# A change to a kernel

A Trainium2 kernel in raw Bass. Each change is traced through the code before it is run; then its result is given, and at the end why.

## The inputs

From the reference program:

~~~python
kernel_name = 'mk_macaron_d1_jaxref_r8_67ffb7'
~~~

The reference program's inputs, by name, type and shape:

~~~text
L0_attn_x: float32 [8, 256, 128]
L0_attn_W_in: float32 [128, 512]
L0_attn_conv_w: float32 [256, 1, 4]
L0_attn_conv_b: float32 [256]
L0_attn_A_log: float32 [16]
L0_attn_D: float32 [256]
L0_attn_W_x: float32 [256, 96]
L0_attn_W_dt: float32 [64, 256]
L0_attn_b_dt: float32 [256]
L0_attn_W_out: float32 [256, 128]
L0_ffn_ln1_g: float32 [128]
L0_ffn_ln1_b: float32 [128]
L0_ffn_attn_w: float32 [128, 128]
L0_ffn_ln2_g: float32 [128]
L0_ffn_ln2_b: float32 [128]
L0_ffn_gate_w: float32 [8, 128]
L0_ffn_gate_proj: float32 [8, 512, 128]
L0_ffn_up_proj: float32 [8, 512, 128]
L0_ffn_down_proj: float32 [8, 128, 512]
~~~

## The kernel

This version passes the check below. Parts that the changes do not touch are left out, as marked.

~~~python
from contextlib import ExitStack
import concourse.bass as bass
from concourse import mybir
ALU = mybir.AluOpType
ACT = mybir.ActivationFunctionType
F32 = mybir.dt.float32
BF16 = mybir.dt.bfloat16
U32 = mybir.dt.uint32
P = 128
D = 128
NT = 16
GT = 4
NG = NT // GT
GW = GT * P
NE = 8
FI = 512
NI = FI // P
DI = 256
NH = DI // P
NB = 8
L = 256
GB = GW // L
NS = 16
# ... lines 24 to 30 stand in the diff
    with ctx:
        def sb(name, shape, dt=F32):
            return ctx.enter_context(nc.sbuf_tensor(name, shape, dt))
        def sem(name):
            return ctx.enter_context(nc.semaphore(name))
        bank = ctx.enter_context(nc.psum_tensor("bank", [P, 8, 512], F32))
        x = sb("x", [P, NT, D])
        normed = sb("normed", [P, NT, D])
        x0 = sb("x0", [P, NT, D])
        hid = sb("hid", [P, NT, D])
        aT = sb("aT", [P, NT * P])
        tT = sb("tT", [P, NT * P])
        gate_w = sb("gate_w", [P, NE, FI])
        up_w = sb("up_w", [P, NE, FI])
        down_w = sb("down_w", [P, NE, NI, D])
        attn_w = sb("attn_w", [P, D])
        router_w = sb("router_w", [P, NE])
        ln_cols = sb("ln_cols", [P, 4])
        ident = sb("ident", [P, P])
        iota8 = sb("iota8", [P, NE])
        eps = sb("eps", [P, 1])
        stats = sb("stats", [P, NT, 6])
        mv = sb("mv", [P, NT, 2])
        std = sb("std", [P, NT])
        rstd = sb("rstd", [P, NT])
        logits = sb("logits", [P, NT, NE])
        top = sb("top", [P, NT, 8])
        topi = sb("topi", [P, NT, 8], U32)
        topf = sb("topf", [P, NT, 2])
# ... lines 60 to 68 stand in the diff
        w_in = sb("w_in", [P, 2 * DI])
        conv_w = sb("conv_w", [P, NH, KC])
        cols = sb("cols", [P, 3, NH])
        w_dtlr = sb("w_dtlr", [P, NH, DR])
        w_bc = sb("w_bc", [P, NH, 3 * 2 * NS])
        w_dt = sb("w_dt", [DR, DI])
        w_out = sb("w_out", [P, NH, D])
        a_col = sb("a_col", [P, NS])
        u_raw = sb("u_raw", [P, NH, NB, L + KC - 1])
        dt = u_raw[:].rearrange("p h b l -> p (h b l)")[:, 0:NH * NB * L].rearrange("p (h b l) -> p h b l", h=NH, b=NB)
# ... lines 79 to 85 stand in the diff
        sel = sb("sel", [96, 2 * NS, P], BF16)
        sp_relu, sp_tmp = sg, act
        sp_exp = aT[:, 0:2 * GW].rearrange("p (s n) -> p s n", s=2)
        sp_ln = aT[:, 2 * GW:4 * GW].rearrange("p (s n) -> p s n", s=2)
        yg = aT[:, 0:NH * GW].rearrange("p (s n) -> p s n", s=NH)
        def scan_buffer(t):
            return t[:].rearrange("p a b -> p (a b)").rearrange("p (s n) -> p s n", s=2)
        decay = scan_buffer(normed)
# ... lines 94 to 99 stand in the diff
        dve_step = sem("dve_step"); act_step = sem("act_step")
        var_ready = sem("var_ready"); std_ready = sem("std_ready"); normed_ready = sem("normed_ready")
# ... lines 102 to 116 stand in the diff
        block = ctx.enter_context(nc.Block())
        LN_RUNS = 2 + 2 + 1 + 2
        FFN_LN = [[0, 1, 2], [4, 5, 6]]
        MAMBA_LN = 3
        TURN = {1: 0, 2: 1, 3: 2, 5: 3, 6: 4}
        @block.sync
        def _(sp):
            sp.dma_start(x[:], a["x"].rearrange("(t p) d -> p t d", p=P)).then_inc(x_in, 16)
            sp.dma_start(ln_cols[:], a["ln_cols"]).then_inc(small_in, 16)
            sp.dma_start(attn_w[:], a["attn_w"]).then_inc(small_in, 16)
            sp.dma_start(router_w[:], a["router_w"]).then_inc(small_in, 16)
            sp.dma_start(gate_w[:], a["gate_w"]).then_inc(big_in, 16)
            sp.dma_start(up_w[:], a["up_w"]).then_inc(big_in, 16)
            sp.dma_start(down_w[:], a["down_w"]).then_inc(big_in, 16)
            sp.dma_start(w_in[:], a["w_in"]).then_inc(mamba_in, 16)
            sp.dma_start(conv_w[:], a["conv_w"]).then_inc(mamba_in, 16)
            sp.dma_start(cols[:], a["cols"]).then_inc(mamba_in, 16)
            sp.dma_start(w_dtlr[:], a["w_dtlr"]).then_inc(mamba_in, 16)
            sp.dma_start(w_bc[:], a["w_bc"]).then_inc(mamba_in, 16)
# ... lines 136 to 145 stand in the diff
            g.memset(ident[:], 0.0).then_inc(pool_step, 1)
            g.memset(sel[:], 0.0).then_inc(pool_step, 1)
# ... lines 148 to 154 stand in the diff
                ins = g.affine_select(out=sel[:], in_=sel[:], compare_op=ALU.not_equal, fill=1.0, base=-32 * part,
# ... lines 156 to 181 stand in the diff
                e, l, r, t = sp_exp[:, s, :], sp_ln[:, s, :], sp_relu[:, s, :], sp_tmp[:, s, :]
                d = dt[:, h, GB * gq:GB * (gq + 1), :].rearrange("p b l -> p (b l)")
                uq = u[:, h, GB * gq:GB * (gq + 1), :].rearrange("p b l -> p (b l)")
                pool.wait_ge(sp_ready, q + 1)
                for ins in (lambda: g.tensor_scalar(t, e, 1.0, 1.0, ALU.add, ALU.subtract),
                            lambda: g.tensor_tensor(t, e, t, ALU.subtract),
                            lambda: g.tensor_tensor(t, t, l, ALU.add),
                            lambda: g.tensor_tensor(d, t, r, ALU.add)):
                    ins().then_inc(pool_step, 1)
# ... lines 191 to 197 stand in the diff
            def std_of(k):
                eng.wait_ge(var_ready, k + 1)
                s.activation(std[:], mv[:, :, 1], ACT.Sqrt, bias=eps[:, 0:1]).then_inc(std_ready, 1)
            def turned_out(k, dst, scale, bias):
                for g in range(NG):
                    n = NG * TURN[k] + g
                    eng.wait_ge(turned, n + 1)
                    s.activation(dst[:, bass.ts(g, GW)], bank[:, n % 2, :], ACT.Identity, bias=bias, scale=scale)\
                        .then_inc(turned_used, 1)
            def ffn(r):
                base = STEPS * r
                std_of(FFN_LN[r][0])
                std_of(FFN_LN[r][1])
                turned_out(FFN_LN[r][1], aT, ln_cols[:, 0:1], ln_cols[:, 1:2])
                std_of(FFN_LN[r][2])
                turned_out(FFN_LN[r][2], tT, ln_cols[:, 2:3], ln_cols[:, 3:4])
                eng.wait_ge(gap_ready, r + 1)
                s.activation(ew[:], gap[:], ACT.Exp).then_inc(ew_ready, 1)
                def silu(n, p):
                    eng.wait_ge(gu_ready, n + 1)
                    eng.wait_ge(mul_done, n + 1)
                    s.activation(sg[:, p, :], bank[:, p, :], ACT.Silu).then_inc(silu_done, 1)
                def evac(n, p):
# ... lines 221 to 240 stand in the diff
            eng.wait_ge(mamba_in, MAMBA_LOADS)
            for g in range(NG):
                eng.wait_ge(uz_ready, g + 1)
                for h in range(NH):
                    s.activation(u_raw[:, h, GB * g:GB * (g + 1), KC - 1:],
                                 bank[:, 4 + h, :].rearrange("p (b l) -> p b l", l=L), ACT.Copy)
                    s.activation(u[:, h, GB * g:GB * (g + 1), :].rearrange("p b l -> p (b l)"), bank[:, 4 + h, :],
                                 ACT.Identity, bias=cols[:, 0, h:h + 1], scale=conv_w[:, h, KC - 1:KC])
                for h in range(NH):
                    ins = s.activation(zs[:, h, bass.ts(g, GW)], bank[:, 6 + h, :], ACT.Silu)
                ins.then_inc(uz_used, 1)
            for h in range(NH):
                eng.wait_ge(conv_done, h + 1)
                uh = u[:, h, :, :].rearrange("p b l -> p (b l)")
                s.activation(uh, uh, ACT.Silu).then_inc(u_ready, 1)
            s.activation(a_col[:], a_col[:], ACT.Exp).then_inc(act_step, 1)
            eng.wait_ge(act_step, 1)
            s.activation(a_col[:], a_col[:], ACT.Copy, scale=-1.0).then_inc(act_step, 1)
            for g in range(NG):
                eng.wait_ge(bcx_ready, g + 1)
                s.activation(dtlr[:, bass.ts(g, GW)], bank[0:DR, g % 2, :], ACT.Copy).then_inc(dtlr_ready, 1)
            for q in range(NG * NH):
                h = q % NH
                p = q % 2
                eng.wait_ge(dtx_ready, q + 1)
                if q >= 2:
                    eng.wait_ge(dt_ready, q - 1)
                x_in_bank = bank[:, 4 + q % 4, :]
                s.activation(sp_exp[:, p, :], x_in_bank, ACT.Abs, bias=cols[:, 2, h:h + 1]).then_inc(act_step, 1)
                s.activation(sp_relu[:, p, :], x_in_bank, ACT.Relu, bias=cols[:, 2, h:h + 1]).then_inc(dtx_used, 1)
                eng.wait_ge(act_step, 2 * q + 3)
                s.activation(sp_exp[:, p, :], sp_exp[:, p, :], ACT.Exp, scale=-1.0).then_inc(act_step, 1)
                eng.wait_ge(act_step, 2 * q + 4)
                s.activation(sp_ln[:, p, :], sp_exp[:, p, :], ACT.Ln, bias=1.0).then_inc(sp_ready, 1)
            eng.wait_ge(zero_ready, 1)
            eng.wait_ge(dt_ready, NG * NH)
            eng.sem_inc(decay_ready, AHEAD)
            decay_v = decay.rearrange("p s (h b l) -> p s h b l", h=NH, b=GB)
            with eng.Fori(0, NG) as c:
                for n in range(NS):
                    m = c * NS + n
                    eng.wait_ge(scan_done, m + 1)
                    eng.sem_inc(decay_begun, 1)
                    for h in range(NH):
                        ins = s.activation(decay_v[:, n % 2, h, :, 1:L], dt[:, h, bass.ts(c, GB), 1:L],
                                           ACT.Exp, scale=a_col[:, n:n + 1])
# ... lines 287 to 289 left out
        def _(pe):
            t = nc.tensor
            def turn_group(k, g):
                n = NG * TURN[k] + g
                pe.wait_ge(normed_ready, n + 1)
                if n >= 2:
                    pe.wait_ge(turned_used, n - 1)
                for i in range(GT):
                    ins = t.transpose(bank[:, n % 2, bass.ts(i, P)], normed[:, GT * g + i, :], ident[:])
                ins.then_inc(turned, 1)
            def ffn(r):
                base = STEPS * r
                k1, k2 = FFN_LN[r][1:]
                for g in range(NG):
                    turn_group(k1, g)
                    n = NG * r + g
                    pe.wait_ge(turned_used, NG * TURN[k1] + g + 1)
                    if n >= 2:
                        pe.wait_ge(attn_used, n - 1)
                    for i in range(GT):
                        ins = t.matmul(bank[:, 2 + g % 2, bass.ts(i, P)], aT[:, bass.ts(GT * g + i, P)], attn_w[:],
                                       start=True, stop=True)
                    ins.then_inc(attn_ready, 1)
                for g in range(NG):
                    turn_group(k2, g)
                    pe.wait_ge(turned_used, NG * TURN[k2] + g + 1)
                    for i in range(GT):
                        j = GT * g + i
# ... lines 318 to 370 stand in the diff
            ffn(0)
            for g in range(NG):
                turn_group(MAMBA_LN, g)
            pe.wait_ge(mamba_in, MAMBA_LOADS)
            for g in range(NG):
                pe.wait_ge(turned_used, NG * TURN[MAMBA_LN] + g + 1)
                if g == 0:
                    pe.wait_ge(x_ready, 1)
                else:
                    pe.wait_ge(uz_used, g)
                for q in range(2 * NH):
                    ins = t.matmul(bank[:, 4 + q, :], w_in[:, bass.ts(q, P)], aT[:, bass.ts(g, GW)], start=True, stop=True)
                ins.then_inc(uz_ready, 1)
            pe.wait_ge(u_ready, NH)
            for g in range(NG):
# ... lines 386 to 388 left out
                for h in range(NH):
                    t.matmul(bank[0:DR, g % 2, :], w_dtlr[:, h, :], u[:, h, GB * g:GB * (g + 1), :].rearrange("p b l -> p (b l)"),
                             start=(h == 0), stop=(h == NH - 1))
                for h in range(NH):
                    ins = t.matmul(bank[0:96, 2 + g % 2, :], w_bc[:, h, :], u[:, h, GB * g:GB * (g + 1), :].rearrange("p b l -> p (b l)"),
                                   start=(h == 0), stop=(h == NH - 1))
                ins.then_inc(bcx_ready, 1)
            pe.wait_ge(uz_used, NG)
            for q in range(NG * NH):
# ... lines 398 to 400 left out
                t.matmul(bank[:, 4 + q % 4, :], w_dt[:, bass.ts(q % NH, P)], dtlr[:, bass.ts(q // NH, GW)],
                         start=True, stop=True).then_inc(dtx_ready, 1)
            pe.wait_ge(bc_split, NG)
            pe.wait_ge(dtx_used, NG * NH)
            pe.sem_inc(bc_ready, AHEAD)
            pe.sem_inc(y_added, AHEAD)
            with pe.Fori(0, NG) as c:
                def spread(n):
                    m = c * NS + n
                    pe.wait_ge(read_done, m + 1)
                    t.matmul(bank[:, n % 2, :], sel[:, n, :], bc_hi[:, bass.ts(c, GW)], start=True, stop=True)
                    t.matmul(bank[:, 2 + n % 2, :], sel[:, NS + n, :], bc_hi[:, bass.ts(c, GW)], start=True, stop=True)\
# ... lines 413 to 415 left out
                for n in range(NS):
                    m = c * NS + n
                    pe.wait_ge(read_done, m + 1 + AHEAD)
                    if n == 0:
                        pe.wait_ge(y_used, c + 1)
                    for h in range(NH):
                        ins = t.matmul(bank[:, 4 + h, :], ident[:], read[:, n % 2, bass.ts(h, GW)],
# ... lines 423 to 427 left out
                for i in range(GT):
                    for h in range(NH):
                        ins = t.matmul(bank[:, 6, bass.ts(i, P)], yg[:, h, bass.ts(i, P)], w_out[:, h, :],
# ... lines 431 to 434 left out
        def _(dve):
            v = nc.vector
            count = [0]
            def settle(ins):
                count[0] += 1
                ins.then_inc(dve_step, 1)
                dve.wait_ge(dve_step, count[0])
            def layer_norm(k, src, dst):
                for j in range(NT):
                    ins = v.bn_stats(stats[:, j, :], src[:, j, :])
                settle(ins)
# ... lines 446 to 449 left out
                settle(v.reciprocal(rstd[:], std[:]))
                for j in range(NT):
                    ins = v.tensor_scalar(dst[:, j, :], src[:, j, :], mv[:, j, 0:1], rstd[:, j:j + 1],
                                          ALU.subtract, ALU.mult)
                    if k in TURN and j % GT == GT - 1:
                        ins.then_inc(normed_ready, 1)
                if k not in TURN:
                    settle(ins)
            def ffn(r):
                base = STEPS * r
                k0, k1, k2 = FFN_LN[r]
                layer_norm(k0, x, x0)
                layer_norm(k1, x0, normed)
                for g in range(NG):
                    dve.wait_ge(attn_ready, NG * r + g + 1)
                    ins = v.tensor_tensor(hid[:, GT * g:GT * (g + 1), :],
                                          bank[:, 2 + g % 2, :].rearrange("p (t d) -> p t d", d=D),
                                          x0[:, GT * g:GT * (g + 1), :], ALU.add)
                    ins.then_inc(attn_used, 1)
                dve.wait_ge(attn_used, NG * (r + 1))
                layer_norm(k2, hid, normed)
                dve.wait_ge(logits_ready, r + 1)
                settle(v.tensor_copy(logits[:].rearrange("p t e -> p (t e)"), bank[:, 7, 0:NT * NE]))
                for j in range(NT):
                    ins = v.max(top[:, j, :], logits[:, j, :])
                settle(ins)
                v.tensor_tensor(gap[:], top[:, :, 1], top[:, :, 0], ALU.subtract).then_inc(gap_ready, 1)
                for j in range(NT):
                    ins = v.max_index(topi[:, j, :], top[:, j, :], logits[:, j, :])
                settle(ins)
                settle(v.tensor_copy(topf[:], topi[:, :, 0:2]))
                dve.wait_ge(ew_ready, r + 1)
                settle(v.tensor_scalar(w[:, 1, :], ew[:], 1.0, None, ALU.add))
# ... lines 483 to 520 stand in the diff
            dve.wait_ge(uz_used, NG)
            for h in range(NH):
                for k in range(KC - 1):
                    ins = v.scalar_tensor_tensor(out=u[:, h, :, :], in0=u_raw[:, h, :, k:k + L], scalar=conv_w[:, h, k:k + 1],
                                                 in1=u[:, h, :, :], op0=ALU.mult, op1=ALU.add)
                    if k < KC - 2:
                        settle(ins)
                ins.then_inc(conv_done, 1)
            for g in range(NG):
                hi = bc_hi[:, bass.ts(g, GW)]
                src = bank[0:96, 2 + g % 2, :]
                dve.wait_ge(bcx_ready, g + 1)
                settle(v.tensor_copy(hi, src))
                settle(v.tensor_tensor(bc_r1, src, hi, ALU.subtract))
                settle(v.tensor_copy(bc_mid[:], bc_r1))
                settle(v.tensor_tensor(bc_r2, bc_r1, bc_mid[:], ALU.subtract))
                v.tensor_copy(hi[32:64, :], bc_mid[32:64, :])
                v.tensor_copy(hi[64:96, :], bc_r2[64:96, :]).then_inc(bc_split, 1)
            dve.wait_ge(dt_ready, NG * NH)
            dve.sem_inc(scan_done, AHEAD)
            dve.sem_inc(read_done, AHEAD)
            dve.sem_inc(y_used, 1)
            wide = [P, NH, GW]
            with dve.Fori(0, NG) as c:
                def drive_of(n):
                    m = c * NS + n
                    dve.wait_ge(bc_ready, m + 1 + AHEAD)
                    v.tensor_tensor(drive[:, n % 2, :].rearrange("p (h t) -> p h t", h=NH), dtu[:, :, bass.ts(c, GW)],
                                    bank[:, n % 2, :].unsqueeze(1).to_broadcast(wide), ALU.mult).then_inc(drive_done, 1)
                drive_of(0)
                for n in range(NS):
                    m = c * NS + n
                    dve.wait_ge(decay_ready, m + 1 + AHEAD)
                    dve.wait_ge(drive_done, m + 1)
                    v.tensor_tensor_scan(out=state[:, n % 2, :], data0=decay[:, n % 2, :], data1=drive[:, n % 2, :],
                                         initial=0.0, op0=ALU.mult, op1=ALU.add).then_inc(scan_done, 1)
                    if n + 1 < NS:
                        drive_of(n + 1)
                    dve.wait_ge(scan_done, m + 1 + AHEAD)
                    dve.wait_ge(y_added, m + 1)
                    v.tensor_tensor(read[:, n % 2, :].rearrange("p (h t) -> p h t", h=NH),
                                    state[:, n % 2, :].rearrange("p (h t) -> p h t", h=NH),
                                    bank[:, 2 + n % 2, :].unsqueeze(1).to_broadcast(wide), ALU.mult).then_inc(read_done, 1)
                dve.wait_ge(y_added, c * NS + (NS + AHEAD))
                for h in range(NH):
                    uc = u[:, h, bass.ts(c, GB), :].rearrange("p b l -> p (b l)")
                    ins = v.scalar_tensor_tensor(out=yg[:, h, :], in0=uc, scalar=cols[:, 1, h:h + 1],
                                                 in1=bank[:, 4 + h, :], op0=ALU.mult, op1=ALU.add)
                ins.then_inc(y_used, 1)
                dve.wait_ge(y_used, c + 2)
                v.tensor_tensor(yg, yg, zs[:, :, bass.ts(c, GW)], ALU.mult).then_inc(yg_ready, 1)
                dve.wait_ge(proj_ready, c + 1)
                xc = x[:, bass.ts(c, GT), :].rearrange("p t d -> p (t d)")
                v.tensor_tensor(xc, bank[:, 6, :], xc, ALU.add).then_inc(x_added, 1)
            dve.wait_ge(x_added, NG)
            dve.sem_inc(x_ready, 1)
            ffn(1)
def kernel(**inputs):
# ... lines 579 to 581 left out
    def of(name):
        return np.asarray(inputs["L0_" + name])
    wx = of("attn_W_x").reshape(NH, P, DR + 2 * NS).transpose(1, 0, 2)
    arrays = {
        "x": of("attn_x").reshape(NT * P, D),
        "ln_cols": np.stack([of("ffn_ln1_g"), of("ffn_ln1_b"), of("ffn_ln2_g"), of("ffn_ln2_b")], axis=1),
        "attn_w": of("ffn_attn_w").T,
        "router_w": of("ffn_gate_w").T,
        "gate_w": of("ffn_gate_proj").transpose(2, 0, 1),
        "up_w": of("ffn_up_proj").transpose(2, 0, 1),
        "down_w": of("ffn_down_proj").reshape(NE, D, NI, P).transpose(3, 0, 2, 1),
        "w_in": of("attn_W_in"),
        "conv_w": of("attn_conv_w").reshape(NH, P, KC).transpose(1, 0, 2),
        "cols": np.stack([of("attn_conv_b"), of("attn_D"), of("attn_b_dt")]).reshape(3, NH, P).transpose(2, 0, 1),
        "w_dtlr": wx[:, :, 0:DR],
        "w_bc": np.concatenate([wx[:, :, DR:]] * 3, axis=2),
        "w_dt": of("attn_W_dt"),
        "w_out": of("attn_W_out").reshape(NH, P, D).transpose(1, 0, 2),
        "A_log": of("attn_A_log"),
# ... lines 601 to 603 left out
    aps = {k[3:]: nc.dram_tensor(k, v.shape, mybir.dt.from_np(v.dtype), kind="ExternalInput").ap()
           for k, v in arrays.items()}
    out = nc.dram_tensor("out", (NT * P, D), F32, kind="ExternalOutput").ap()
    macaron(nc, aps, out)
    r = run_bass_kernel_spmd(nc, [arrays], core_ids=[0])
    return r.results[0]["out"].reshape(NB, L, D)
~~~

## The check

Each version is built for the chip and then run in the instruction-level simulator with its race detector on. The run must end, and the outputs must be finite and agree with the reference within bounds. A version can fail by a data race, a semaphore race, a deadlock, NaN or inf, wrong values, a read of memory that it has not written, or a refusal by the build. The simulator fills memory that was never written with NaN and refuses most reads of bytes that still belong to an earlier tile. The race detector takes semaphore waits and drains, with what follows from them, as order. Queue order serves between TensorE's matmuls and transposes, except in the row-tile case below; on another engine it does not order a compute instruction's write after an earlier compute instruction's read, whatever the distance. It also counts as data races, when nothing orders them, two engines on one PSUM bank and 32-partition quadrant, reads included; two matmuls from different row tiles of one tiling mode into one bank and quadrant; and two Pool instructions in which different Q7 cores both read or both write the same 16 partitions, the cores being counted from each operand's start partition. A wait on an engine's compute instruction covers its earlier compute instructions. Most reads of SBUF or PSUM bytes last written under another tensor's name are refused, padding included.

## Change 1, to the kernel above

~~~diff
--- before.py
+++ after.py
@@ -24,7 +24,11 @@
 DR = 64
 KC = 4
 EPS = 1e-5
-STEPS = NT * NE
+TOPK = 2
+NA = TOPK * NT
+RING = 4
+STEPS = -(-((TOPK * NT * P - NE) // P + NE) // RING) * RING
+NOWHERE = TOPK * NT * P
 AHEAD = 2
 def macaron(nc, a, out):
     ctx = ExitStack()
@@ -60,9 +64,34 @@
         gap = sb("gap", [P, NT])
         ew = sb("ew", [P, NT])
         w = sb("w", [P, 2, NT])
-        pick = sb("pick", [P, NT, NE])
-        comb = sb("comb", [P, NT, NE])
+        rows = sb("rows", [P, RING, D])
         tile = sb("tile", [P, 2, P])
+        y_row = sb("y_row", [P, RING, D])
+        upper = sb("upper", [P, P])
+        ones = sb("ones", [P, P])
+        iota_lane = sb("iota_lane", [P, P])
+        lane = sb("lane", [P, 1])
+        hot = sb("hot", [P, TOPK, NT, NE])
+        both = sb("both", [P, NT, NE])
+        tot = sb("tot", [P, NE, NT])
+        incl = sb("incl", [P, NE, NT])
+        keep = sb("keep", [P, NE, NT])
+        over = sb("over", [P, NE, NT])
+        e_tiles = sb("e_tiles", [P, NE])
+        e_end = sb("e_end", [P, NE])
+        e_base = sb("e_base", [P, NE])
+        slot = sb("slot", [P, NA])
+        slot_i = sb("slot_i", [P, 3, NA], U32)
+        slot_f = sb("slot_f", [P, 2, NA])
+        found = sb("found", [P, 3, STEPS])
+        dest_f = sb("dest_f", [P, STEPS])
+        dest = sb("dest", [P, STEPS], U32)
+        source = sb("source", [P, STEPS], U32)
+        dest_now = sb("dest_now", [P, RING], U32)
+        source_now = sb("source_now", [P, RING], U32)
+        past = sb("past", [P, STEPS, NE])
+        expert_f = sb("expert_f", [P, STEPS])
+        expert = sb("expert", [P, STEPS], mybir.dt.int32)
         sg = sb("sg", [P, 2, FI])
         act = sb("act", [P, 2, FI])
         actT = sb("actT", [P, 2, FI])
@@ -79,7 +108,10 @@
         u = sb("u", [P, NH, NB, L])
         zs = sb("zs", [P, NH, NT * P])
         dtu = sb("dtu", [P, NH, NT * P])
-        dtlr = sb("dtlr", [DR, NT * P])
+        dtlr = tT[0:DR, :]
+        hots = dtu[:].rearrange("p h n -> p (h n)").bitcast(BF16)
+        low_hot = hots[:, 0:NA * P].rearrange("p (c n) -> p c n", c=NA)
+        high_hot = hots[:, NA * P:NA * (P + 3 * STEPS)].rearrange("p (c a n) -> p c a n", c=NA, a=3)
         bc_hi = sb("bc_hi", [96, NT * P], BF16)
         bc_mid = sb("bc_mid", [96, GW], BF16)
         bc_r1, bc_r2 = actT[0:96, 0, :], actT[0:96, 1, :]
@@ -94,6 +126,15 @@
         drive = scan_buffer(x0)
         state = scan_buffer(hid)
         read = tT[:].rearrange("p (s n) -> p s n", s=2)
+        t_rows = nc.dram_tensor("t_rows", [NT * P, D], F32, kind="Internal").ap()
+        y_rows = nc.dram_tensor("y_rows", [TOPK * NT * P, D], F32, kind="Internal").ap()
+        t_out = sem("t_out")
+        gathered = [sem(f"gathered{b}") for b in range(RING)]
+        y_sent = [sem(f"y_sent{b}") for b in range(RING)]
+        y_back = [sem(f"y_back{g}") for g in range(NG)]
+        both_ready = sem("both_ready"); ranks_ready = sem("ranks_ready"); hot_ready = sem("hot_ready")
+        found_ready = sem("found_ready"); plan_ready = sem("plan_ready")
+        in_turned = sem("in_turned"); in_taken = sem("in_taken"); y_taken = sem("y_taken")
         x_in = sem("x_in"); small_in = sem("small_in"); big_in = sem("big_in"); mamba_in = sem("mamba_in")
         out_sent = sem("out_sent")
         consts = sem("consts"); pool_step = sem("pool_step")
@@ -102,15 +143,15 @@
         turned = sem("turned"); turned_used = sem("turned_used")
         attn_ready = sem("attn_ready"); attn_used = sem("attn_used")
         logits_ready = sem("logits_ready"); gap_ready = sem("gap_ready"); ew_ready = sem("ew_ready")
-        tile_ready = sem("tile_ready"); gu_ready = sem("gu_ready"); silu_done = sem("silu_done")
+        gu_ready = sem("gu_ready"); silu_done = sem("silu_done")
         mul_done = sem("mul_done"); turn_done = sem("turn_done"); evac_done = sem("evac_done")
-        down_done = sem("down_done"); acc_done = sem("acc_done")
+        down_done = sem("down_done")
         x_ready = sem("x_ready")
         uz_ready = sem("uz_ready"); uz_used = sem("uz_used")
         conv_done = sem("conv_done"); u_ready = sem("u_ready")
         bcx_ready = sem("bcx_ready"); bc_split = sem("bc_split"); dtlr_ready = sem("dtlr_ready")
         dtx_ready = sem("dtx_ready"); dtx_used = sem("dtx_used"); sp_ready = sem("sp_ready"); x_added = sem("x_added")
-        dt_ready = sem("dt_ready"); zero_ready = sem("zero_ready"); decay_begun = sem("decay_begun")
+        dt_ready = sem("dt_ready"); wait_carrier = sem("wait_carrier"); zero_ready = sem("zero_ready"); index_ready = sem("index_ready"); decay_begun = sem("decay_begun")
         bc_ready = sem("bc_ready"); decay_ready = sem("decay_ready"); drive_done = sem("drive_done")
         scan_done = sem("scan_done"); read_done = sem("read_done"); y_added = sem("y_added")
         yg_ready = sem("yg_ready"); y_used = sem("y_used"); proj_ready = sem("proj_ready")
@@ -136,10 +177,20 @@
             sp.dma_start(w_dt[:], a["w_dt"]).then_inc(mamba_in, 16)
             sp.dma_start(w_out[:], a["w_out"]).then_inc(mamba_in, 16)
             sp.dma_start(a_col[:], a["A_log"].partition_broadcast(P)).then_inc(mamba_in, 16)
+            for r in range(2):
+                sp.wait_ge(normed_ready, NG * (TURN[FFN_LN[r][2]] + 1))
+                sp.dma_start(t_rows.rearrange("(t p) d -> p t d", p=P), normed[:]).then_inc(t_out, 16)
+                for b in range(RING):
+                    sp.wait_ge(y_sent[b], 16 + 16 * (r + 1) * STEPS // RING)
+                y_view = y_rows.rearrange("(k g t p) d -> g k p t d", k=TOPK, g=NG, p=P)
+                for g in range(NG):
+                    for k, dst in ((0, normed), (1, x0)):
+                        sp.dma_start(dst[:, GT * g:GT * (g + 1), :], y_view[g, k]).then_inc(y_back[g], 16)
             sp.wait_ge(x_ready, 3)
             sp.dma_start(out.rearrange("(t p) d -> p t d", p=P), x[:]).then_inc(out_sent, 16)
             sp.wait_ge(out_sent, 16)
         MAMBA_LOADS = 16 * 8
+        CONSTS = 10
         @block.gpsimd
         def _(pool):
             g = nc.gpsimd
@@ -148,7 +199,15 @@
             g.memset(eps[:], EPS).then_inc(consts, 1)
             g.iota(iota8[:], [[1, NE]], base=0, channel_multiplier=0, allow_small_or_imprecise_dtypes=True).then_inc(consts, 1)
             g.memset(u_raw[:, :, :, 0:KC - 1], 0.0).then_inc(consts, 1)
-            pool.wait_ge(pool_step, 2)
+            g.memset(ones[:], 1.0).then_inc(consts, 1)
+            g.memset(upper[:], 1.0).then_inc(pool_step, 1)
+            g.memset(keep[:], 1.0).then_inc(pool_step, 1)
+            g.iota(iota_lane[:], [[1, P]], base=0, channel_multiplier=0, allow_small_or_imprecise_dtypes=True).then_inc(consts, 1)
+            g.iota(lane[:], [[0, 1]], base=0, channel_multiplier=1, allow_small_or_imprecise_dtypes=True).then_inc(consts, 1)
+            pool.wait_ge(pool_step, 4)
+            g.memset(keep[:, :, 0:1], 0.0).then_inc(consts, 1)
+            g.affine_select(out=upper[:], in_=upper[:], compare_op=ALU.is_gt, fill=0.0, base=0,
+                            pattern=[[1, P]], channel_multiplier=-1).then_inc(consts, 1)
             g.affine_select(out=ident[:], in_=ident[:], compare_op=ALU.not_equal, fill=1.0, base=0,
                             pattern=[[-1, P]], channel_multiplier=1).then_inc(consts, 1)
             for part in range(3):
@@ -156,26 +215,48 @@
                                       pattern=[[-1, 2 * NS], [0, P]], channel_multiplier=1)
                 if part < 2:
                     ins.then_inc(pool_step, 1)
-                    pool.wait_ge(pool_step, 3 + part)
+                    pool.wait_ge(pool_step, 5 + part)
                 else:
                     ins.then_inc(consts, 1)
-            def token_tiles(r):
+            def gather_and_scatter(r):
                 base = STEPS * r
-                def copy(t, parity, free):
-                    if free is not None:
-                        pool.wait_ge(gu_ready, free)
-                    g.tensor_copy(tile[:, parity, :], tT[:, bass.ts(t, P)]).then_inc(tile_ready, 1)
-                pool.wait_ge(turned_used, NG * (TURN[FFN_LN[r][2]] + 1))
-                for t in range(2):
-                    copy(t, t, base - NE * (2 - t) + NE if r else None)
-                with pool.Fori(1, NT // 2) as tt:
-                    for k in range(2):
-                        copy(2 * tt + k, k, (2 * tt + k) * NE + (base - NE))
-            token_tiles(0)
+                def gather(b):
+                    g.indirect_dma_start(out=rows[:, b, :], out_offset=None, in_=t_rows,
+                                         in_offset=bass.IndirectOffsetOnAxis(ap=source_now[:, b:b + 1], axis=0),
+                                         bounds_check=NT * P - 1, oob_is_err=False).then_inc(gathered[b], 16)
+                def scatter(n, b):
+                    pool.wait_ge(y_taken, n + (base + 2))
+                    pool.sem_inc(wait_carrier, 1)
+                    g.indirect_dma_start(out=y_rows, out_offset=bass.IndirectOffsetOnAxis(ap=dest_now[:, b:b + 1], axis=0),
+                                         in_=y_row[:, b, :], in_offset=None,
+                                         bounds_check=NOWHERE - 1, oob_is_err=False).then_inc(y_sent[b], 16)
+                def index(of, now, n, b):
+                    g.tensor_copy(now[:, b:b + 1], of[:, bass.ds(n, 1)]).then_inc(index_ready, 1)
+                pool.wait_ge(plan_ready, r + 1)
+                pool.wait_ge(t_out, 16 * (r + 1))
+                for b in range(RING):
+                    index(source, source_now, b, b)
+                    pool.wait_ge(index_ready, 2 * base + b + 1)
+                    gather(b)
+                with pool.Fori(0, STEPS // RING - 1) as q:
+                    for b in range(RING):
+                        n = q * RING + b
+                        index(source, source_now, n + RING, b)
+                        index(dest, dest_now, n, b)
+                        pool.wait_ge(index_ready, n * 2 + (2 * base + RING + 2))
+                        pool.wait_ge(in_turned, n + (base + 1))
+                        pool.sem_inc(wait_carrier, 1)
+                        gather(b)
+                        scatter(n, b)
+                for b in range(RING):
+                    n = STEPS - RING + b
+                    index(dest, dest_now, n, b)
+                    pool.wait_ge(index_ready, 2 * base + STEPS + n + 1)
+                    scatter(n, b)
+            gather_and_scatter(0)
             pool.wait_ge(turned, NG * (TURN[MAMBA_LN] + 1))
             g.memset(decay.rearrange("p s (b l) -> p s b l", l=L)[:, :, :, 0:1], 0.0).then_inc(zero_ready, 1)
-            steps = 2
-            steps = 4
+            steps = 6
             for q in range(NG * NH):
                 gq, h = q // NH, q % NH
                 s = q % 2
@@ -191,7 +272,7 @@
                     steps += 1
                     pool.wait_ge(pool_step, steps)
                 g.tensor_tensor(dtu[:, h, bass.ts(gq, GW)], d, uq, ALU.mult).then_inc(dt_ready, 1)
-            token_tiles(1)
+            gather_and_scatter(1)
         @block.scalar
         def _(eng):
             s = nc.scalar
@@ -221,20 +302,30 @@
                     eng.wait_ge(turn_done, n + 1 + AHEAD)
                     eng.wait_ge(down_done, n + 1)
                     s.activation(actT[:, p, :], bank[:, 4 + p, :], ACT.Copy).then_inc(evac_done, 1)
+                def take_in(n, p):
+                    eng.wait_ge(in_turned, n + 1)
+                    s.activation(tile[:, p, :], bank[:, 7, 0:P], ACT.Identity, bias=ln_cols[:, 3:4], scale=ln_cols[:, 2:3])\
+                        .then_inc(in_taken, 1)
+                def step(n, k, ahead=2):
+                    if ahead > 0:
+                        silu(n + 1, (k + 1) % 2)
+                    if ahead > 1:
+                        take_in(n + 2, k % 2)
+                    evac(n, k % 2)
+                take_in(base, 0)
+                take_in(base + 1, 1)
                 silu(base, 0)
-                with eng.Fori(0, NT - 1) as j:
-                    for k in range(NE):
-                        silu(j * NE + (base + k + 1), (k + 1) % 2)
-                        evac(j * NE + (base + k), k % 2)
-                for k in range(NE):
-                    n = base + STEPS - NE + k
-                    if k < NE - 1:
-                        silu(n + 1, (k + 1) % 2)
-                    evac(n, k % 2)
-            eng.wait_ge(consts, 5)
+                step(base, 0)
+                with eng.Fori(0, STEPS // RING - 1) as q:
+                    for k in range(1, RING + 1):
+                        step(q * RING + (base + k), k)
+                for k in range(1, RING):
+                    step(base + STEPS - RING + k, k, RING - 1 - k)
+            eng.wait_ge(consts, CONSTS)
             eng.wait_ge(small_in, 16 * 3)
             eng.sem_inc(silu_done, AHEAD)
             eng.sem_inc(evac_done, AHEAD)
+            eng.sem_inc(in_taken, 1)
             ffn(0)
             std_of(MAMBA_LN)
             turned_out(MAMBA_LN, aT, 1.0, 0.0)
@@ -318,53 +409,67 @@
                         ins = t.matmul(bank[:, 7, bass.ts(j, NE)], tT[:, bass.ts(j, P)], router_w[:],
                                        start=True, stop=True)
                 ins.then_inc(logits_ready, 1)
-                pe.wait_ge(gap_ready, r + 1)
-                def gate_up(n, p, e, q):
-                    if e == 0:
-                        pe.wait_ge(tile_ready, q)
+                pe.wait_ge(both_ready, r + 1)
+                pe_flat = both[:].rearrange("p t e -> p (t e)")
+                t.matmul(bank[:, 6, 0:NT * NE], upper[:], pe_flat, start=True, stop=True)
+                t.matmul(bank[:, 6, 128:128 + NT * NE], ones[:], pe_flat, start=True, stop=True).then_inc(ranks_ready, 1)
+                pe.wait_ge(hot_ready, r + 1)
+                for c in range(NA):
+                    ins = t.matmul(bank[:, 7, 0:3 * STEPS], low_hot[:, c, :],
+                                   high_hot[:, c, :, :].rearrange("p a n -> p (a n)"), start=(c == 0), stop=(c == NA - 1))
+                ins.then_inc(found_ready, 1)
+                def turn_in(n, k, turn):
+                    pe.wait_ge(gathered[k % RING], turn)
+                    pe.wait_ge(in_taken, n + 1)
+                    t.transpose(bank[:, 7, 0:P], rows[:, k % RING, :], ident[:]).then_inc(in_turned, 1)
+                def gate_up(n, k, m):
+                    e = pe.value_load(expert[0:1, bass.ds(m, 1)], min_val=0, max_val=NE - 1)
+                    pe.wait_ge(in_taken, n + 1 + 1)
                     pe.wait_ge(silu_done, n + 1)
                     pe.wait_ge(mul_done, n + 1)
-                    t.matmul(bank[:, p, :], tile[:, q_parity(q), :], gate_w[:, e, :], start=True, stop=True)
-                    t.matmul(bank[:, 2 + p, :], tile[:, q_parity(q), :], up_w[:, e, :], start=True, stop=True)\
-                        .then_inc(gu_ready, 1)
-                parity_of = {}
-                def q_parity(q):
-                    return parity_of["now"]
+                    t.matmul(bank[:, k % 2, :], tile[:, k % 2, :], gate_w[:, bass.ds(e, 1), :].rearrange("p a n -> p (a n)"),
+                             start=True, stop=True)
+                    t.matmul(bank[:, 2 + k % 2, :], tile[:, k % 2, :], up_w[:, bass.ds(e, 1), :].rearrange("p a n -> p (a n)"),
+                             start=True, stop=True).then_inc(gu_ready, 1)
                 def turn(n, p):
                     pe.wait_ge(mul_done, n + 1 + AHEAD)
                     pe.wait_ge(evac_done, n + 1)
                     for i in range(NI):
                         ins = t.transpose(bank[:, 4 + p, bass.ts(i, P)], act[:, p, bass.ts(i, P)], ident[:])
                     ins.then_inc(turn_done, 1)
-                def down(n, p, e):
+                def down(n, p, m):
+                    e = pe.value_load(expert[0:1, bass.ds(m, 1)], min_val=0, max_val=NE - 1)
                     pe.wait_ge(evac_done, n + 1 + AHEAD)
-                    pe.wait_ge(acc_done, n + 1)
+                    pe.wait_ge(y_taken, n + 1)
                     for i in range(NI):
-                        ins = t.matmul(bank[:, 6 + p, 0:D], actT[:, p, bass.ts(i, P)], down_w[:, e, i, :],
+                        ins = t.matmul(bank[:, 6, 0:D], actT[:, p, bass.ts(i, P)],
+                                       down_w[:, bass.ds(e, 1), i, :].rearrange("p a n -> p (a n)"),
                                        start=(i == 0), stop=(i == NI - 1))
                     ins.then_inc(down_done, 1)
-                def step(n, k, tiles, first=False, last=False):
-                    k1 = k + 1
-                    if not last:
-                        parity_of["now"] = (k1 // NE) % 2
-                        gate_up(n + 1, k1 % 2, k1 % NE, tiles(k1 // NE))
+                def step(m, k, turns, ahead=2, first=False):
+                    n = m + base
+                    if ahead > 0:
+                        gate_up(n + 1, k + 1, m + 1)
                     turn(n, k % 2)
+                    if ahead > 1:
+                        turn_in(n + 2, k + 2, turns((k + 2) // RING))
                     if not first:
-                        down(n - 1, (k - 1) % 2, (k - 1) % NE)
+                        down(n - 1, (k - 1) % 2, m - 1)
+                pe.wait_ge(plan_ready, r + 1)
                 pe.wait_ge(big_in, 16 * 3)
-                t0 = NT * r
-                parity_of["now"] = 0
-                gate_up(base, 0, 0, t0 + 1)
-                for k in range(NE):
-                    step(base + k, k, lambda d: t0 + d + 1, first=(k == 0))
-                with pe.Fori(0, NT // 2 - 1) as jj:
-                    for k in range(NE, 3 * NE):
-                        step(jj * (2 * NE) + (base + k), k, lambda d: jj * 2 + (t0 + d + 1))
-                for k in range(NE):
-                    kk = STEPS - NE + k
-                    step(base + kk, kk, lambda d: t0 + d + 1, last=(k == NE - 1))
-                down(base + STEPS - 1, (STEPS - 1) % 2, NE - 1)
-            pe.wait_ge(consts, 5)
+                t0 = 16 * (base // RING)
+                turn_in(base, 0, t0 + 16)
+                turn_in(base + 1, 1, t0 + 16)
+                gate_up(base, 0, 0)
+                step(0, 0, lambda d: t0 + 16 * d + 16, first=True)
+                with pe.Fori(0, STEPS // RING - 1) as q:
+                    for k in range(1, RING + 1):
+                        step(q * RING + k, k, lambda d: q * 16 + (t0 + 16 * d + 16))
+                for k in range(1, RING):
+                    m = STEPS - RING + k
+                    step(m, m, lambda d: t0 + 16 * d + 16, ahead=RING - 1 - k)
+                down(base + STEPS - 1, (STEPS - 1) % 2, STEPS - 1)
+            pe.wait_ge(consts, CONSTS)
             pe.wait_ge(small_in, 16 * 3)
             pe.sem_inc(turn_done, AHEAD)
             pe.sem_inc(down_done, AHEAD)
@@ -483,38 +588,94 @@
                 settle(v.reciprocal(w[:, 0, :], w[:, 1, :]))
                 settle(v.tensor_tensor(w[:, 1, :], w[:, 0, :], ew[:], ALU.mult))
                 full = [P, NT, NE]
-                for k, dst in ((0, comb), (1, pick)):
-                    settle(v.tensor_tensor(dst[:], iota8[:].unsqueeze(1).to_broadcast(full),
+                for k in range(TOPK):
+                    settle(v.tensor_tensor(hot[:, k], iota8[:].unsqueeze(1).to_broadcast(full),
                                            topf[:, :, k:k + 1].to_broadcast(full), ALU.is_equal))
-                    settle(v.tensor_tensor(dst[:], dst[:], w[:, k, :].unsqueeze(2).to_broadcast(full), ALU.mult))
-                settle(v.tensor_tensor(comb[:], comb[:], pick[:], ALU.add))
+                v.tensor_tensor(both[:], hot[:, 0], hot[:, 1], ALU.add).then_inc(both_ready, 1)
+                dve.wait_ge(ranks_ready, r + 1)
+                settle(v.tensor_copy(tot[:], bank[:, 6, 128:128 + NT * NE].rearrange("p (t e) -> p e t", e=NE)))
+                flat = [t[:].rearrange("p e t -> p (e t)") for t in (keep, tot, incl)]
+                settle(v.tensor_tensor_scan(out=flat[2], data0=flat[0], data1=flat[1], initial=0.0,
+                                            op0=ALU.mult, op1=ALU.add))
+                settle(v.tensor_scalar(over[:], iota_lane[:, 0:NT].unsqueeze(1).to_broadcast([P, NE, NT]), float(P), None, ALU.mult))
+                settle(v.tensor_tensor(over[:], incl[:, :, NT - 1:NT].to_broadcast([P, NE, NT]), over[:], ALU.is_gt))
+                settle(v.tensor_reduce(e_tiles[:], over[:], mybir.AxisListType.X, ALU.add))
+                settle(v.tensor_tensor_scan(out=e_end[:], data0=ones[:, 0:NE], data1=e_tiles[:], initial=0.0,
+                                            op0=ALU.mult, op1=ALU.add))
+                settle(v.tensor_tensor(e_base[:], e_end[:], e_tiles[:], ALU.subtract))
+                settle(v.tensor_scalar(e_base[:], e_base[:], float(P), None, ALU.mult))
+                settle(v.tensor_tensor(incl[:], incl[:], tot[:], ALU.subtract))
+                settle(v.tensor_tensor(incl[:], incl[:], e_base[:].unsqueeze(2).to_broadcast([P, NE, NT]), ALU.add))
+                place = both[:]
+                settle(v.tensor_tensor(place, bank[:, 6, 0:NT * NE].rearrange("p (t e) -> p t e", e=NE),
+                                       incl[:].rearrange("p e t -> p t e"), ALU.add))
+                for k in range(TOPK):
+                    settle(v.tensor_tensor(hot[:, k], hot[:, k], place, ALU.mult))
+                settle(v.tensor_reduce(slot[:], hot[:].rearrange("p k t e -> p (k t) e"), mybir.AxisListType.X, ALU.add))
+                settle(v.tensor_copy(slot_i[:, 0, :], slot[:]))
+                v.tensor_scalar(slot_i[:, 1, :], slot_i[:, 0, :], P - 1, None, ALU.bitwise_and)
+                settle(v.tensor_scalar(slot_i[:, 2, :], slot_i[:, 0, :], P.bit_length() - 1, None, ALU.logical_shift_right))
+                settle(v.tensor_copy(slot_f[:], slot_i[:, 1:3, :]))
+                v.tensor_tensor(low_hot, iota_lane[:].unsqueeze(1).to_broadcast([P, NA, P]),
+                                slot_f[:, 0, :].unsqueeze(2).to_broadcast([P, NA, P]), ALU.is_equal)
+                settle(v.tensor_tensor(high_hot[:, :, 0, :], iota_lane[:, 0:STEPS].unsqueeze(1).to_broadcast([P, NA, STEPS]),
+                                       slot_f[:, 1, :].unsqueeze(2).to_broadcast([P, NA, STEPS]), ALU.is_equal))
+                v.tensor_scalar(high_hot[:, :, 1, :], high_hot[:, :, 0, :], lane[:, 0:1], None, ALU.mult)
+                v.tensor_tensor(high_hot[:, :, 2, :], high_hot[:, :, 0, :],
+                                iota_lane[:, 0:NA].unsqueeze(2).to_broadcast([P, NA, STEPS]), ALU.mult).then_inc(hot_ready, 1)
+                wide = [P, STEPS, NE]
+                settle(v.tensor_tensor(past[:], e_end[:].unsqueeze(1).to_broadcast(wide),
+                                       iota_lane[:, 0:STEPS].unsqueeze(2).to_broadcast(wide), ALU.is_le))
+                settle(v.tensor_reduce(expert_f[:], past[:], mybir.AxisListType.X, ALU.add))
+                settle(v.tensor_scalar(expert_f[:], expert_f[:], float(NE - 1), None, ALU.min))
+                v.tensor_copy(expert[:], expert_f[:])
+                dve.wait_ge(found_ready, r + 1)
+                settle(v.tensor_copy(found[:].rearrange("p a n -> p (a n)"), bank[:, 7, 0:3 * STEPS]))
+                settle(v.scalar_tensor_tensor(out=dest_f[:], in0=found[:, 2, :], scalar=float(P), in1=found[:, 1, :],
+                                              op0=ALU.mult, op1=ALU.add))
+                settle(v.tensor_copy(dest[:], dest_f[:]))
+                settle(v.tensor_scalar(source[:], dest[:], NT * P - 1, None, ALU.bitwise_and))
+                settle(v.tensor_scalar(found[:, 0, :], found[:, 0, :], -float(NOWHERE), float(NOWHERE), ALU.mult, ALU.add))
+                settle(v.tensor_tensor(dest_f[:], dest_f[:], found[:, 0, :], ALU.add))
+                v.tensor_copy(dest[:], dest_f[:]).then_inc(plan_ready, 1)
                 def mul(n, p):
                     dve.wait_ge(silu_done, n + 1 + AHEAD)
                     dve.wait_ge(turn_done, n + 1)
                     v.tensor_tensor(act[:, p, :], bank[:, 2 + p, :], sg[:, p, :], ALU.mult).then_inc(mul_done, 1)
-                def acc(n, p, j, e):
+                def take(n, k, turn):
+                    dve.wait_ge(y_sent[k % RING], turn)
                     dve.wait_ge(down_done, n + 1 + AHEAD)
-                    dve.wait_ge(acc_done, n + AHEAD)
-                    v.scalar_tensor_tensor(out=hid[:, j, :], in0=bank[:, 6 + p, 0:D], scalar=comb[:, j, e:e + 1],
-                                           in1=hid[:, j, :], op0=ALU.mult, op1=ALU.add).then_inc(acc_done, 1)
-                for k in range(NE):
-                    mul(base + k, k % 2)
-                    if k >= 2:
-                        acc(base + k - 2, k % 2, 0, k - 2)
-                with dve.Fori(1, NT) as j:
-                    jm = j - 1
-                    for k in range(NE):
-                        mul(j * NE + (base + k), k % 2)
-                        acc(j * NE + (base + k - 2), k % 2, j if k >= 2 else jm, (k - 2) % NE)
-                for k in range(NE, NE + 2):
-                    acc(base + STEPS - NE + k - 2, k % 2, NT - 1, k - 2)
-                dve.wait_ge(acc_done, base + STEPS + AHEAD)
-                settle(v.scalar_tensor_tensor(out=x[:], in0=hid[:], scalar=0.5, in1=x[:], op0=ALU.mult, op1=ALU.add))
+                    v.tensor_copy(y_row[:, k % RING, :], bank[:, 6, 0:D]).then_inc(y_taken, 1)
+                def step(n, k, turns, first=False):
+                    mul(n, k % 2)
+                    if not first:
+                        take(n - 1, k - 1, turns((k - 1) // RING))
+                t0 = 16 * (base // RING)
+                step(base, 0, None, first=True)
+                with dve.Fori(0, STEPS // RING - 1) as q:
+                    for k in range(1, RING + 1):
+                        step(q * RING + (base + k), k, lambda d: q * 16 + (t0 + 16 * d + 16))
+                for k in range(STEPS - RING + 1, STEPS):
+                    step(base + k, k, lambda d: t0 + 16 * d + 16)
+                take(base + STEPS - 1, STEPS - 1, t0 + 16 * ((STEPS - 1) // RING) + 16)
+                for g in range(NG):
+                    dve.wait_ge(y_back[g], 16 * TOPK * (r + 1))
+                    for k, src in ((0, normed), (1, x0)):
+                        for j in range(GT * g, GT * (g + 1)):
+                            ins = v.scalar_tensor_tensor(out=hid[:, j, :], in0=src[:, j, :], scalar=w[:, k, j:j + 1],
+                                                         in1=hid[:, j, :], op0=ALU.mult, op1=ALU.add)
+                        settle(ins)
+                    now = slice(GT * g, GT * (g + 1))
+                    ins = v.scalar_tensor_tensor(out=x[:, now, :], in0=hid[:, now, :], scalar=0.5, in1=x[:, now, :],
+                                                 op0=ALU.mult, op1=ALU.add)
+                settle(ins)
                 dve.sem_inc(x_ready, 1)
             dve.wait_ge(x_in, 16)
-            dve.wait_ge(consts, 5)
+            dve.wait_ge(consts, CONSTS)
             dve.sem_inc(mul_done, AHEAD)
-            dve.sem_inc(acc_done, AHEAD)
+            dve.sem_inc(y_taken, 1)
+            for b in range(RING):
+                dve.sem_inc(y_sent[b], 16)
             ffn(0)
             layer_norm(MAMBA_LN, x, normed)
             dve.wait_ge(mamba_in, MAMBA_LOADS)
~~~

### Trace

1. The diff, in order.
- Constants: NA=32, RING=4, NOWHERE=4096. (4096-8)//128+8 = 39, rounded up to STEPS=40.
- SBUF: `pick`, `comb` go; rings `rows`, `y_row`, plan buffers and index columns come.
- `dtlr` becomes a view of `tT`; `hots` is a BF16 view of `dtu`.
- DRAM `t_rows`, `y_rows`; new semaphores; `tile_ready`, `acc_done` removed.
- SP: store `normed`, load `y_rows` into `normed` and `x0`.
- Pool: more constants, `gather_and_scatter`; `steps` 4 to 6.
- ACT: `take_in` reads bank 7. PE: rank, find, `turn_in`, dynamic expert, bank 6 for down.
- DVE: the plan, `take`, combine.

2. Space, in bytes per partition. Six 8192 buffers and three 16384 weights: 98304. Small old ones, `attn_w` to `w`: 3668. New block, `rows` to `expert`, `tile` included: 13700. `sg`, `act`, `actT`: 12288. `w_in` to `a_col`: 5496. `u_raw` 16576 plus `u`, `zs`, `dtu` at 16384: 65728. `bc_hi`, `bc_mid`, `sel`: 13312. The sum is 212496; 208 KiB is 212992. Rounding each to 32 bytes adds about 112. It fits, narrowly; the Trainium skill gives usable SBUF as about 208 KiB.

3. Views. `low_hot` takes 4096 and `high_hot` 32*3*40 = 3840 BF16 elements, 7936 of 8192. Values are 0/1, lane up to 127 and chunk up to 31, exact in BF16. Pool rewrites `dtu` in the mamba phase after `plan_ready`, which follows `found_ready`. DVE rewrites `dtu` in r=1 after its drives were waited on through `drive_done`. `dtlr` occupies `tT` until the dt matmuls; DVE writes `read` only after `dt_ready` 8, which follows `dtx_ready`. The tensor names stay the same.

4. Constants. `consts` increments: eps, iota8, u_raw, ones, iota_lane, lane, keep column, upper, ident, last sel part = 10 = CONSTS. `pool_step`: ident, sel, upper, keep = 4; sel parts make 5 and 6; `steps = 6` agrees.

5. Plan arithmetic. `upper` keeps j-p>0, so the matmul gives the count of earlier lanes. `keep` zero at t=0 restarts the scan per expert. `over` counts t with total > 128t, which is ceil(total/128). `place` = exclusive rank + earlier tiles + expert base. `both` is overwritten after `ranks_ready`, so PE has read it. Two experts per token give 32 chunks, c = 16k+t. The one-hot matmul yields count, lane and chunk at [slot & 127, slot >> 7]; at most 39 tiles. `dest` = 128c+lane equals the `(k g t p)` row. An empty slot gets 0+4096, above `bounds_check` 4095, and is skipped; its source is row 0, a legal read. `expert` counts `e_end <= n`, capped at 7. All 4096 rows of `y_rows` are written.

6. Same-engine DVE order: intermediate results are settled where the next instruction reads them. `slot_i[:, 1, :]` is unsettled, but the next line's settle covers it. `expert` is covered by the later `plan_ready`. The last `high_hot` writes are covered by `hot_ready`.

7. PSUM. Bank 7: logits are copied and settled before `both_ready`; `found` is settled before `plan_ready`, on which PE waits before `turn_in`. Bank 6: both rank reads precede `hot_ready`; `down` follows `plan_ready`. Afterwards `turn_in(n)` waits `in_taken >= n+1`, which with the initial 1 means n takes done; `down(n)` waits `y_taken >= n+1`, so take n-1 is done. Each bank has one reader at a time.

8. `tile`: `take_in(n+2)` overwrites what `gate_up(n)` reads. It waits for the transpose n+2, issued after `gate_up(n)`; the skill says matmuls complete in order. Closed by `eng.wait_ge(in_turned, n + 1)`.

9. Loop counts, PE: step 0, then m=1..36, then 37, 38, 39 with ahead 2, 1, 0. `turn_in` reaches 39 at m=37. Gather i needs 16*(i//4+1): q=0, k=1: row 3, d=0, 16; q=4, k=2: row 20, d=1, 64+16+16 = 96 = 16*6; m=37: 39//4=9, 160. r=1: t0=160. ACT makes the same trips. DVE takes: take 0 needs `y_sent` 16, the initial increment; take 4 needs 32, scatter 0; the last needs 160. SP needs 16+160 in each ring slot, ten scatters.

10. Could Pool and PE block each other? take(n) follows down(n) in PE step n+1, behind `turn_in(n+3)`. Gather n+3 is issued in Pool trip n-1, before that trip's scatter. For n=0, gathers 0..3 are in the prologue. Trip n waits `in_turned` n and then `y_taken` n; both are reachable. In ACT, `silu(n+1)`, `take_in(n+2)`, `evac(n)` match PE's `gate_up`, `turn`, `turn_in`, `down`. No cycle.

11. `index_ready`: prologue 4, loop trip n reaches 2base+4+2(n+1), as the wait says; n=35 gives 76; tail n=36 waits 77. Total 80 = 2*STEPS, matching `2 * base` in r=1.

12. Is `source_now[:, b]` rewritten while gather n still uses it? `index(source, ..., n + RING, b)` stands before `pool.wait_ge(in_turned, ...)`, so the gather's DMA may not have landed. The skill says Q7 cores generate SWDGE descriptors and the SDMA engines only consume them, so the offsets are a Pool read. Between that gather and the rewrite, Pool waits on `index_ready` of a later Pool instruction, which covers earlier ones: after gather 0 comes the wait for 2. The same holds for `dest_now` after scatter n-4. If a checker charges the offset read to the DMA itself, nothing orders it for gather 0; this stays the main doubt.

13. Data rings: `rows` b is refilled after `in_turned`; `y_row` b after `y_sent`. `t_rows` is read after `t_out`. SP overwrites `normed` only after all scatters, hence after `t_out`. The two loads per `y_back[g]` are awaited at 32, then 64. In r=1, scatters follow `plan_ready`, behind the earlier `y_back` waits. Combine settles between k=0 and k=1 on `hid`.

14. PE's removed waits: `tile_ready`, `acc_done` and `gap_ready` are replaced by `in_taken`, `y_taken`, `both_ready`. Operands are legal: transposes are fp32, Pool touches no PSUM, the BF16 matmul accumulates in fp32 PSUM.

15. No fault is proved. The riskiest access is the rewrite of `source_now` and `dest_now`, closed by the `index_ready` waits on later Pool instructions; the narrow SBUF margin, about 200 bytes, comes next. The forecast is a pass, with a data race as the alternative.

Verdict before the run: it passes the check (chance of passing: 68 in 100).

### Result

The version failed with a data race.

~~~text
RaceCondition: Single-core race (core 0)
WRITE(source_now) without proper synchronization with prior op READ(source_now) that updates gathered0 to 16, but this WRITE only waited on gathered0 >= 0.
Prior Instruction I-133 :  PL DMACopy out=[dt.float32@rows_set:[[512, 128], [1, 128]]] in=[dt.float32@t_rows_set:[[128, 2048], [1, 128]], dt.uint32@source_now_set:[[4, 128], [1, 1]], R[Pool_val_2047_131]] queue=qPoolDynamic mode=Copy oob_is_err=False cce_op=AluOpType.bypass single_packet=False ant_dge_precooked=False  update:S[gathered0]+=16
Current Instruction I-154 :  PL TensorCopy out=[dt.uint32@source_now_set:[[4, 128], [1, 1]]] in=[dt.uint32@source_set:R[Pool_tmp_161][[40, 128], [1, 1]]]  update:S[index_ready]++1
~~~

## Trying a fix

Step 12 names this fault: I-133, `gather(0)`, reads `source_now` as a DMA, finished only at `gathered0` 16; I-154 rewrites it at `gathered0` 0. `index_ready` does not cover DMAs. `source_now` must follow `in_turned`, which follows PE's `gathered` wait; `dest_now` has the same slip and needs `y_sent`.

~~~diff
--- before.py
+++ after.py
@@ -242,8 +242,9 @@
                     for b in range(RING):
                         n = q * RING + b
+                        pool.wait_ge(in_turned, n + (base + 1))
                         index(source, source_now, n + RING, b)
+                        pool.wait_ge(y_sent[b], q * 16 + (16 * (base // RING) + 16))
                         index(dest, dest_now, n, b)
                         pool.wait_ge(index_ready, n * 2 + (2 * base + RING + 2))
-                        pool.wait_ge(in_turned, n + (base + 1))
                         pool.sem_inc(wait_carrier, 1)
                         gather(b)
@@ -251,4 +252,5 @@
                 for b in range(RING):
                     n = STEPS - RING + b
+                    pool.wait_ge(y_sent[b], 16 * ((base + STEPS) // RING))
                     index(dest, dest_now, n, b)
                     pool.wait_ge(index_ready, 2 * base + STEPS + n + 1)
~~~

`in_turned` n+1 follows the full count of gather n, and `y_sent[b]` at 16q+16 counts DVE's initial 16 and q earlier scatters; the tail waits for 160, then 320 in the second round. All awaited DMAs are already issued, so no cycle appears. `index_ready` counts stay. The remaining risk is a later race that this one hid, such as overlapping scatters into `y_rows`. A pass is more likely than not. Chance of passing: 77 in 100.

The patched version stopped with an error in the simulator.

~~~text
RuntimeError: Attempt to update semaphore #105 y_sent0 in software dma but it must start at 0 and instead its value is 16
~~~

### A second try, on top of the first

The run got past the race on `source_now`; that fault is gone, and one it hid shows. The message says that `y_sent0` holds 16 when a software DMA first updates it, and must hold 0. The 16 is DVE's start credit, `dve.sem_inc(y_sent[b], 16)`, which change 1 added so that take 0 to take 3 need no scatter; scatter 0 comes after it through `y_taken`. A repair has to drop the credit and count scatters alone, so every wait on `y_sent` goes down by 16: SP waits for 160(r+1), Pool's loop for 16q+160r, its tail for 144 or 304, and DVE's takes follow once its `t0` starts 16 lower. Take n then waits for n//4 scatters. `gathered`, `t_out` and `y_back` have no credit; the other credited semaphores here are not updated by a DMA.

~~~diff
--- before.py
+++ after.py
@@ -182,5 +182,5 @@
                 sp.dma_start(t_rows.rearrange("(t p) d -> p t d", p=P), normed[:]).then_inc(t_out, 16)
                 for b in range(RING):
-                    sp.wait_ge(y_sent[b], 16 + 16 * (r + 1) * STEPS // RING)
+                    sp.wait_ge(y_sent[b], 16 * (r + 1) * STEPS // RING)
                 y_view = y_rows.rearrange("(k g t p) d -> g k p t d", k=TOPK, g=NG, p=P)
                 for g in range(NG):
@@ -244,5 +244,5 @@
                         pool.wait_ge(in_turned, n + (base + 1))
                         index(source, source_now, n + RING, b)
-                        pool.wait_ge(y_sent[b], q * 16 + (16 * (base // RING) + 16))
+                        pool.wait_ge(y_sent[b], q * 16 + 16 * (base // RING))
                         index(dest, dest_now, n, b)
                         pool.wait_ge(index_ready, n * 2 + (2 * base + RING + 2))
@@ -252,5 +252,5 @@
                 for b in range(RING):
                     n = STEPS - RING + b
-                    pool.wait_ge(y_sent[b], 16 * ((base + STEPS) // RING))
+                    pool.wait_ge(y_sent[b], 16 * ((base + STEPS) // RING - 1))
                     index(dest, dest_now, n, b)
                     pool.wait_ge(index_ready, 2 * base + STEPS + n + 1)
@@ -653,5 +653,5 @@
                     if not first:
                         take(n - 1, k - 1, turns((k - 1) // RING))
-                t0 = 16 * (base // RING)
+                t0 = 16 * (base // RING) - 16
                 step(base, 0, None, first=True)
                 with dve.Fori(0, STEPS // RING - 1) as q:
@@ -677,6 +677,4 @@
             dve.sem_inc(mul_done, AHEAD)
             dve.sem_inc(y_taken, 1)
-            for b in range(RING):
-                dve.sem_inc(y_sent[b], 16)
             ffn(0)
             layer_norm(MAMBA_LN, x, normed)
~~~

Each `y_sent` now starts at 0 and only scatters raise it, ten per ring slot and round. All four waiting places drop by the same 16, so the order stays: take 39 waits for 144, SP for 160. The first waits, on Pool and DVE, ask for 0 and pass at once, rightly, since nothing precedes them. The risks are such a wait for 0 held in a register and a later race not yet reached; a pass remains likelier. Chance of passing: 77 in 100.

The patched version passed the check.

The run confirms both patches together; the patched version was not run on a chip. They cure the race on `source_now` and the semaphore's start value. The `dest_now` wait was not tested alone. Given up are the index copies of tile 0 ahead of transpose 0, and that of tile 39 ahead of scatter 35's completion, in each round.

## Why change 1 failed

The deciding rule comes from the first message: an indirect DMA's offset column counts as read until the DMA's own semaphore has its full count. The Trainium skill's page on DMA agrees in general: the completion semaphore is the order available. Before the change these lines did not exist: in the expert rounds Pool copied `tT` into `tile` and issued no indirect DMA, so no index column was reused.

The second rule comes from the second message: a semaphore that a software DMA updates has to be 0 at that DMA's first use of it. The same page asks for this. A start credit belongs on a compute semaphore, or in the counts of the waits.

Harm from the first fault on a chip is unclear. The skill says that Q7 cores compute the descriptors and each core is strict FIFO, so the offsets may have been consumed before a later Pool copy ends; nothing printed settles it.

The trace in hindsight. Step 12 found the place and settled it wrongly: "Pool waits on `index_ready` of a later Pool instruction, which covers earlier ones". It assumed that the gather's read ends with its Pool instruction. The gather's completion is `.then_inc(gathered[b], 16)`, and before the copy no wait on Pool follows from it. The step even wrote that nothing would order the read if it were charged to the DMA; step 15 then treated that as closed.

"The same holds for `dest_now`" fails likewise. Before rewriting column 3 for tile 39, Pool has waited for `y_taken` only through take 38, which does not follow from scatter 35's completion. No run named this race, so it stays likely; the patched version waits there on `y_sent[b]` for 144 or 304, with the start credit gone.

Step 9 took "`y_sent` 16, the initial increment" as a matter of counting and did not ask whether a semaphore raised by a software DMA may start above 0. Its sums, like those of steps 2 and 11, recount correctly, but the credit was the second fault.

To carry over. When an index column for an indirect DMA is reused, look for a wait that follows that DMA's own completion semaphore before the column is rewritten; under this checker a wait on a later compute instruction of the issuing engine does not by itself serve. Give no start credit to a semaphore that a software DMA updates.
